# A change to a kernel

A Trainium2 kernel in raw Bass. Each change is traced through the code before it is run; then its result is given, and at the end why.

## The inputs

From the reference program:

~~~python
kernel_name = 'mk_prb_d1_jaxref_r8_3b51a7'
_drawn_inputs = setup_inputs
def setup_inputs(seed: int=0):
    np.random.seed(seed)
    _w = jnp.asarray
    def _L0_attn_setup():
        import jax, jax.numpy as jnp
        import numpy as np
        B, S, D, H = (2, 256, 256, 16)
        HD = D // H
        key = jax.random.key(seed)
        ks = jax.random.split(key, 5)
        scale = 0.02
        return {'hidden_states': jax.random.normal(ks[0], (B, S, D), dtype=jnp.float32), 'Wqkv_w': jax.random.normal(ks[1], (3 * D, D), dtype=jnp.float32) * scale, 'Wqkv_b': jax.random.normal(ks[2], (3 * D,), dtype=jnp.float32) * scale, 'out_w': jax.random.normal(ks[3], (D, D), dtype=jnp.float32) * scale, 'out_b': jax.random.normal(ks[4], (D,), dtype=jnp.float32) * scale}
    _L0_attn_in = _L0_attn_setup()
    def _L0_ffn_setup():
        import jax, jax.numpy as jnp
        import numpy as np
        CAP_FACTOR = 1.25
        MIN_CAPACITY = 4
        def _capacity(num_tokens, num_experts):
            cap = int(np.floor(CAP_FACTOR * num_tokens / num_experts))
            cap += cap % 2
            return max(cap, MIN_CAPACITY)
        key = jax.random.key(seed)
        k1, k2, k3, k4 = jax.random.split(key, 4)
        B, S, H, I, E = (4, 256, 256, 1024, 8)
        inputs = jax.random.normal(k1, (B, S, H), dtype=jnp.float32)
        gate_weight = jax.random.normal(k2, (E, H), dtype=jnp.float32) * np.sqrt(0.1 / H)
        wi = jax.random.normal(k3, (E, H, I), dtype=jnp.float32) * np.sqrt(0.1 / H)
        wo = jax.random.normal(k4, (E, I, H), dtype=jnp.float32) * np.sqrt(0.1 / I)
        return {'inputs': inputs, 'gate_weight': gate_weight, 'wi': wi, 'wo': wo}
    _L0_ffn_in = _L0_ffn_setup()
    _d = {'L0_attn_hidden_states': _L0_attn_in['hidden_states'], 'L0_attn_Wqkv_w': _L0_attn_in['Wqkv_w'], 'L0_attn_Wqkv_b': _L0_attn_in['Wqkv_b'], 'L0_attn_out_w': _L0_attn_in['out_w'], 'L0_attn_out_b': _L0_attn_in['out_b'], 'L0_ffn_gate_weight': _L0_ffn_in['gate_weight'], 'L0_ffn_wi': _L0_ffn_in['wi'], 'L0_ffn_wo': _L0_ffn_in['wo']}
    _x0 = _d['L0_attn_hidden_states']
    _d['L0_attn_hidden_states'] = jax.random.normal(jax.random.fold_in(jax.random.key(seed), 1), (4, 512, 256), dtype=_x0.dtype)
    del _x0
    return _d
def setup_inputs(seed=0):
    import zlib
    import numpy as np
    out = dict(_drawn_inputs(seed))
    spreads = {}
    factors = {'L0_attn_Wqkv_w': 8.0,
     'L0_attn_Wqkv_b': 7.451,
     'L0_attn_out_w': 5.837,
     'L0_attn_out_b': 12.34,
     'L0_ffn_gate_weight': 5.624,
     'L0_ffn_wi': 5.288,
     'L0_ffn_wo': 5.146}
    for name, (base, spread) in spreads.items():
        noise = np.random.default_rng([zlib.crc32(name.encode()), seed]).standard_normal(out[name].shape)
        drawn = base * np.exp(spread * noise) if base else spread * noise
        out[name] = jnp.asarray(drawn.astype(out[name].dtype))
    for name, factor in factors.items():
        out[name] = (out[name] * factor).astype(out[name].dtype)
    return out
~~~

## The kernel

This version passes the check below. Parts that the changes do not touch are left out, as marked.

~~~python
from contextlib import ExitStack
import concourse.bass as bass
from concourse import mybir
F32 = mybir.dt.float32
F32R = mybir.dt.float32r
BF16 = mybir.dt.bfloat16
I32 = mybir.dt.int32
ALU = mybir.AluOpType
ACT = mybir.ActivationFunctionType
AX_X = mybir.AxisListType.X
P = 128
Q_TERMS = (0, 0, 1, 1, 0, 2)
K_TERMS = (0, 1, 0, 1, 2, 0)
def before(index, limit):
    return index < limit if isinstance(index, int) else True
def after(index, limit):
    return index > limit if isinstance(index, int) else True
def transformer_block(nc, x_in, wqkv_in, bqkv_in, wo_in, bo_in, gate_in, wi_in, wout_in, out):
    B, S, D = x_in.shape
    T = B * S
    NT = T // P
    TB = S // P
    KT = D // P
    H = 16
    HD = D // H
    E, _, FF = wi_in.shape
    CAP = int(1.25 * T / E)
    CAP += CAP % 2
    FT = FF // P
    HALF = FT // 2
    SLOTS = E * CAP
    EPS = 1e-5
    SCALE = float(HD) ** -0.5
    NTERM = len(Q_TERMS)
    MAX_ROW = NTERM * HD
    ROWS = MAX_ROW + 2
    HG = 4
    GROUPS = B * H // HG
    PAIRS = GROUPS // 2
    GPB = H // HG
    ROW_TILES = [(r, min(P, CAP - r)) for r in range(0, CAP, P)]
    VG = D + E
    QK_TILES = 2 * KT
    RING = 3
    XT_BANKS = (0, 4)
    STACK = H * S
    assert S == 4 * P and D == 2 * P and FT == 8 and len(ROW_TILES) == 3 and GPB == 4 and HG * HD * 2 == P
    ctx = ExitStack()
    with ctx:
        def sem(name):
            return ctx.enter_context(nc.semaphore(name))
        base = (nc.sbuf_base + 31) // 32 * 32
        ARENA = 206 * 1024
        ctx.enter_context(nc.sbuf_tensor("arena", [P, ARENA // 4], F32))
        cursor = [0]
        def place(name, shape, dtype, at=None):
            size = 2 if dtype == BF16 else 4
            for n in shape[1:]:
                size *= n
            size = (size + 31) // 32 * 32
            offset = cursor[0] if at is None else at
            tensor = nc.alloc_sbuf_tensor_at(name, shape, dtype, offset=base + offset)
            if at is None:
                cursor[0] += size
                assert cursor[0] <= ARENA, (name, cursor[0])
            return tensor, offset + size
        def new(name, shape, dtype):
            return place(name, shape, dtype)[0]
# ... lines 69 to 158 left out
        ps = ctx.enter_context(nc.psum_tensor("ps", [P, 8, 512], F32))
        parts_d = nc.dram_tensor("parts_scratch", [B, 2, 3, D, S], BF16).ap()
        xd_d = nc.dram_tensor("slots_scratch", [SLOTS + T, D], F32).ap()
        yd_d = nc.dram_tensor("expert_rows_scratch", [SLOTS, D], F32).ap()
# ... lines 163 to 181 left out
        d_xd0 = sem("d_xd0")
        d_xd, s_xdT, s_xdh, s_xdl = sem("d_xd"), sem("s_xdT"), sem("s_xdh"), sem("s_xdl")
        s_h, s_gelu, s_gh, s_gl = sem("s_h"), sem("s_gelu"), sem("s_gh"), sem("s_gl")
        s_y, s_yT, s_yb, s_yr, d_y = sem("s_y"), sem("s_yT"), sem("s_yb"), sem("s_yr"), sem("d_y")
        d_gather, s_wy, s_comb = sem("d_gather"), sem("s_wy"), sem("s_comb")
        d_stack = sem("d_stack")
        s_vz, s_vslot = sem("s_vz"), sem("s_vslot")
        s_smax, s_red, s_mhi, s_msplit = sem("s_smax"), sem("s_red"), sem("s_mhi"), sem("s_msplit")
        s_mT, s_mev = sem("s_mT"), sem("s_mev")
        d_mrow = [sem("d_mrow0"), sem("d_mrow1")]
# ... lines 192 to 195 left out
        def piece(k, wi_t, wo_t):
            half = k % 2
            if k < 2:
                return wi_t[:, :, half * HALF * P:(half + 1) * HALF * P]
            return wo_t[:, half * HALF:(half + 1) * HALF, :]
        x_tiles = x_in.rearrange("b (t p) d -> b p t d", p=P)
        out_tiles = out.rearrange("b (t p) d -> b p t d", p=P)
        wi_flat = wi_in.rearrange("e (k p) f -> p (e k) f", p=P)
        wout_flat = wout_in.rearrange("e (t p) d -> p (e t) d", p=P)
        N_QK = B * QK_TILES
        def stack_at(pair, is_k):
            p4 = pair % 4
            return p4 * 2 * HG * S + (p4 // 2) * STACK + (STACK if is_k else 0)
        def wait_used(eng, k, e):
            if k < 2:
                eng.wait_ge(s_h, FT * e + HALF * (k + 1))
            else:
                eng.wait_ge(s_yhalf if k == 2 else s_y, e + 1)
        LOADS_W, LOADS_SMALL = 4, 1
        STACK_LOADS = 2 * NTERM + 1
        block = ctx.enter_context(nc.Block())
        @block.sync
        def _(sp):
            for b in range(B):
                sp.dma_start(acc[:, b * TB:(b + 1) * TB, :], x_tiles[b]).then_inc(d_x[b], 16)
            def load_piece(k, e):
                if after(e, 0):
                    sp.wait_ge(w_lo[k], e)
                if k < 2:
                    src = wi_flat[:, bass.ds(e * KT, KT), (k % 2) * HALF * P:(k % 2 + 1) * HALF * P]
                else:
                    src = wout_flat[:, bass.ds(e * FT + (k % 2) * HALF, HALF), :]
                sp.dma_start(piece(k, raw_wi, raw_wo), src).then_inc(d_raw[k], 16)
            def load_rows(e):
                sp.wait_ge(s_xdT, e)
                sp.dma_start(xd[:, 0:2, :], xd_d[bass.ds(e * CAP, 2 * P), :].rearrange("(t p) d -> p t d", p=P)
                             ).then_inc(d_xd, 16)
                sp.dma_start(xd[0:CAP - 2 * P, 2, :], xd_d[bass.ds(e * CAP + 2 * P, CAP - 2 * P), :]).then_inc(d_xd, 16)
            def store_rows(e):
                sp.wait_ge(s_yr, 2 * e + 2)
                sp.dma_start(yd_d[bass.ds(e * CAP, 2 * P), :].rearrange("(t p) d -> p t d", p=P), y_rows[:, 0:2, :]
                             ).then_inc(d_y, 16)
                sp.dma_start(yd_d[bass.ds(e * CAP + 2 * P, CAP - 2 * P), :], y_rows[0:CAP - 2 * P, 2, :]).then_inc(d_y, 16)
            def load_stack(b):
                for which, terms in enumerate((Q_TERMS, K_TERMS)):
                    for r, part in enumerate(terms):
                        at = (b % 2) * 2 * STACK + which * STACK
                        dst = stack[r * HD:(r + 1) * HD, at:at + STACK].rearrange("p (h s) -> p h s", s=S)
                        src = parts_d[b, which, part].rearrange("(h d) s -> d h s", d=HD)
                        sp.dma_start(dst, src).then_inc(d_stack, 16)
                at = (b % 2) * 2 * STACK + STACK
                sp.dma_start(stack[MAX_ROW:ROWS, at:at + STACK].rearrange("r (n c) -> r n c", c=P),
                             onesb[0:2, :].unsqueeze(1).to_broadcast([2, STACK // P, P])).then_inc(d_stack, 16)
            sp.wait_ge(d_x[B - 1], 16)
            for k in (0, 1, 2, 3):
                load_piece(k, 0)
            for n in range(N_QK):
                b, m = divmod(n, QK_TILES)
                sp.wait_ge(s_lo, n + 1)
                dst = parts_d[b, m // KT].rearrange("c (m p) s -> p c m s", p=P)[:, :, m % KT, :]
                sp.dma_start(dst, parts[:, n % RING, :, :]).then_inc(d_parts[n % RING], 16)
            load_piece(0, 1)
            load_piece(1, 1)
            load_rows(1)
            for n in range(RING):
                sp.wait_ge(d_parts[n], 16 * ((N_QK - n + RING - 1) // RING))
            load_stack(0)
            def expert(e):
                if before(e, E - 2):
                    load_rows(e + 2)
                if after(e, 0):
                    store_rows(e - 1)
                if before(e, E - 1):
                    load_piece(2, e + 1)
                    load_piece(3, e + 1)
                if before(e, E - 2):
                    load_piece(0, e + 2)
                    load_piece(1, e + 2)
            expert(0)
            with sp.Fori(1, E - 2) as e:
                expert(e)
            expert(E - 2)
            expert(E - 1)
            store_rows(E - 1)
            wait_used(sp, 3, E - 1)
            sp.wait_ge(d_stack, 16 * STACK_LOADS)
            load_stack(1)
            def load_max(g, hg):
                sp.wait_ge(s_mev, g + 1)
                at = (g // GPB % 2) * 2 * STACK + hg * HG * S
                for r in range(2):
                    dst = stack[MAX_ROW + r:MAX_ROW + r + 1, at:at + HG * S].rearrange("r (c t) -> r c t", t=P)
                    sp.dma_start(dst, mrow[16 * r:16 * r + 16, g % 2, :]).then_inc(d_mrow[g % 2], 16)
            load_max(0, 0)
            for b in range(B):
                for hg in range(GPB):
                    g = GPB * b + hg + 1
                    if g < GROUPS:
                        load_max(g, g % GPB)
                    if hg == 3 and b + 2 < B:
                        sp.wait_ge(s_exp, 16 * GPB * (b + 1) + 2)
                        sp.wait_ge(d_stack, 16 * STACK_LOADS * (b + 2))
                        load_stack(b + 2)
                    if hg == 2 and b > 0:
                        sp.wait_ge(s_acc, GPB * b + 2)
                        sp.dma_start(out_tiles[b - 1], acc[:, (b - 1) * TB:b * TB, :]).then_inc(d_out, 16)
            sp.wait_ge(s_acc, GPB * B + 2)
            sp.dma_start(out_tiles[B - 1], acc[:, (B - 1) * TB:, :]).then_inc(d_out, 16)
            sp.wait_ge(d_out, 16 * B)
        @block.gpsimd
        def _(pool):
            pool.memset(ident[:], 0.0).then_inc(s_pool, 1)
            pool.memset(identb[:], 0.0).then_inc(s_pool, 1)
            pool.memset(earlier[:], 1.0).then_inc(s_pool, 1)
            pool.wait_ge(s_pool, 3)
            for m in (ident, identb):
                pool.affine_select(out=m[:], in_=m[:], compare_op=ALU.not_equal, fill=1.0, base=0,
                                   pattern=[[-1, P]], channel_multiplier=1).then_inc(s_const, 1)
            pool.affine_select(out=earlier[:], in_=earlier[:], compare_op=ALU.is_gt, fill=0.0, base=0,
                               pattern=[[1, P]], channel_multiplier=-1).then_inc(s_const, 1)
            pool.memset(onesb[:], 1.0).then_inc(s_const, 1)
            pool.memset(zeros[:], 0.0).then_inc(s_pool, 1)
            for e in range(E):
                pool.memset(descend[:, e:e + 1], float(E - e)).then_inc(s_const, 1)
                pool.memset(starts[:, e:e + 1], float(e * CAP)).then_inc(s_const, 1)
            pool.iota(m_i[:], [[1, NT * E]], base=0, channel_multiplier=-1).then_inc(s_const, 1)
            pool.iota(dump_i[:], [[P, NT]], base=SLOTS, channel_multiplier=1).then_inc(s_const, 1)
            pool.wait_ge(s_pool, 4)
            pool.wait_ge(d_x[B - 1], 16)
            per = SLOTS // P
            pool.dma_start(xd_d[0:SLOTS, :].rearrange("(p r) d -> p r d", r=per),
                           zeros[:, :].unsqueeze(1).to_broadcast([P, per, D])).then_inc(d_zero, 16)
            pool.wait_ge(s_wTh, 6)
            pool.memset(bvb[:], 1.0).then_inc(s_pool, 1)
            pool.wait_ge(s_pool, 5)
            for kt in range(KT):
                pool.tensor_scalar(bvb[:, kt, :], bvb[:, kt, :], b_cols[:, QK_TILES + kt:QK_TILES + kt + 1], None, ALU.mult).then_inc(s_bvb, 1)
            pool.wait_ge(s_bvb, KT)
            pool.tensor_copy(bvb_h[:], bvb[:]).then_inc(s_bvb, 1)
            pool.wait_ge(s_bvb, KT + 1)
            pool.tensor_tensor(bvb_l[:], bvb[:], bvb_h[:].bitcast(F32), ALU.subtract).then_inc(s_bvb, 1)
            pool.wait_ge(d_zero, 16)
            pool.wait_ge(s_index, 1)
            for t in range(NT):
                pool.indirect_dma_start(out=xd_d, out_offset=bass.IndirectOffsetOnAxis(ap=to_slot[:, t:t + 1], axis=0),
                                        in_=xn[:, t, :], in_offset=None).then_inc(d_scatter, 16)
            def split_low(k, e):
                pool.wait_ge(w_hi[k], e + 1)
                pool.tensor_tensor(piece(k, wi_l, wo_l), piece(k, raw_wi, raw_wo), piece(k, wi_h, wo_h).bitcast(F32),
                                   ALU.subtract).then_inc(w_lo[k], 1)
            pool.wait_ge(d_scatter, 16 * NT)
            pool.dma_start(xd[:, 0:2, :], xd_d[0:2 * P, :].rearrange("(t p) d -> p t d", p=P)).then_inc(d_xd0, 16)
            pool.dma_start(xd[0:CAP - 2 * P, 2, :], xd_d[2 * P:CAP, :]).then_inc(d_xd0, 16)
            split_low(2, 0)
            def expert(e):
                split_low(3, e)
                if before(e, E - 1):
                    split_low(2, e + 1)
            with pool.Fori(0, E - 1) as e:
                expert(e)
            expert(E - 1)
            pool.wait_ge(s_bias, 1)
            for b in range(B):
                t0 = b * TB
                pool.tensor_tensor(acc[:, t0:t0 + TB, :], acc[:, t0:t0 + TB, :],
                                   bias[:, :].unsqueeze(1).to_broadcast([P, TB, D]), ALU.add).then_inc(s_xb, 1)
            pool.wait_ge(s_qk, N_QK)
            pool.wait_ge(s_bias, 1)
            pool.memset(vslot[:], 0.0).then_inc(s_vz, 1)
            pool.wait_ge(s_vz, 1)
            pool.memset(vslot[:, :, :, :, HD:HD + 1], 1.0).then_inc(s_vz, 1)
            def copy_v(pair, u):
                g = 2 * pair + u
                if after(g, 1):
                    pool.wait_ge(s_pv, TB * g - TB)
                src = vg[:, bass.ds(pair // 2 * TB, TB), bass.ds(pair % 2 * 2 * HG * HD + u * HG * HD, HG * HD)]
                pool.tensor_copy(vslot[:, u, :, :, 0:HD], src.rearrange("p t (j c) -> p t j c", j=HG)
                                 ).then_inc(s_vslot, 1)
# ... lines 374 to 394 left out
        def _(act):
# ... lines 396 to 400 left out
            def weight_banks():
                for kt in range(KT):
                    yield wT_h[:, kt, 0:512], ps[:, 2 + kt, :]
                for kt in range(KT):
                    yield wT_h[:, kt, 512:512 + VG], ps[:, 4 + kt, 0:VG]
                yield woT_h[:], ps[:, 6, :].rearrange("p (k d) -> p k d", k=KT)
                yield b_cols[:], ps[:, 7, 0:3 * KT]
            def root(b):
                act.wait_ge(s_var, b + 1)
                act.activation(vare[:, b, :], vare[:, b, :], ACT.Sqrt).then_inc(s_root, 1)
# ... lines 411 to 415 left out
            def split_high(k, e):
                act.wait_ge(d_raw[k], 16 * e + 16)
                if after(e, 0):
                    wait_used(act, k, e - 1)
                act.activation(piece(k, wi_h, wo_h), piece(k, raw_wi, raw_wo), ACT.Copy).then_inc(w_hi[k], 1)
# ... lines 421 to 431 left out
            def middle_part(n):
                act.wait_ge(s_r, n + 1)
                act.activation(parts[:, n % RING, 1, :], qkr[:, n % 2, :], ACT.Copy).then_inc(s_mid, 1)
# ... lines 435 to 450 left out
            def rows_high(e):
                act.wait_ge(s_xdT, e + 1)
                if after(e, 0):
                    wait_used(act, 1, e - 1)
                act.activation(xdT_h[:], ps[:, 4:6, 0:CAP], ACT.Copy).then_inc(s_xdh, 1)
            def turn_max(g, u):
                act.wait_ge(s_mT, g + 1)
                act.activation(mrow[:, u, :], ps[0:32, 7, 0:P // 2].bitcast(BF16), ACT.Copy).then_inc(s_mev, 1)
            def gelu(e, i):
                n = FT * e + i
                act.wait_ge(s_h, n + 1)
                if after(n, 1):
                    act.wait_ge(s_gl, n - 1)
                act.activation(g32[:, i % 2, :], ps[:, i % 2, 0:CAP], ACT.Gelu).then_inc(s_gelu, 1)
            def expert(e):
                for i in range(FT):
                    gelu(e, i)
                    if i == 1:
                        split_high(3, e)
                    if i == 5 and before(e, E - 1):
                        split_high(0, e + 1)
                if before(e, E - 1):
                    split_high(1, e + 1)
                    rows_high(e + 1)
                    split_high(2, e + 1)
                else:
                    turn_max(0, 0)
                act.wait_ge(s_y, e + 1)
                if after(e, 0):
                    act.wait_ge(s_yb, e)
                act.activation(yT[:], ps[:, 2:4, 0:CAP], ACT.Copy).then_inc(s_yT, 1)
# ... lines 482 to 486 left out
            def take_out(g, u):
                act.wait_ge(s_pv, TB * g + TB)
                if after(g, 1):
                    act.wait_ge(s_pt, g - 1)
                act.activation(poT[:, u, :], ps[:, 6, :], ACT.Copy).then_inc(s_po, 1)
            def context_high(q):
                act.wait_ge(s_cT, q + 1)
                act.activation(ctxT_h[:], ps[:, 7, :], ACT.Copy).then_inc(s_cTh, 1)
            def group(p, u):
                g = 2 * p + u
                for st in range(TB):
                    if after(g, 0):
                        act.wait_ge(s_pv, TB * g + st + 1 - TB)
                    for j in range(HG):
                        n = 16 * g + HG * st + j
                        act.wait_ge(s_st, n + 1)
                        act.activation(probs[:, st, j, :], ps[:, 4 + j % 2, :], ACT.Exp, scale=SCALE
                                       ).then_inc(s_exp, 1)
                    if st == 0 and after(g, 0):
                        take_out(g - 1, 1 - u)
                    if st == 1 and (u == 0 or before(p, PAIRS - 1)):
                        turn_max(g + 1, 1 - u)
                if u == 0 and after(p, 0):
                    context_high(p - 1)
            act.sem_inc(s_exp, 2)
# ... lines 512 to 523 left out
        def _(dve):
            ln, route = [0], [0]
            def chain(counter, semaphore, instruction):
                instruction.then_inc(semaphore, 1)
                counter[0] += 1
                dve.wait_ge(semaphore, counter[0])
            def statistics(b):
                dve.wait_ge(d_x[b], 16)
                for t in range(TB):
                    last = dve.bn_stats(stats[:, t, :], acc[:, b * TB + t, :])
                chain(ln, s_ln, last)
                for t in range(TB):
                    last = dve.bn_aggr(mv[:, b, t, :], stats[:, t, :])
                chain(ln, s_ln, last)
                dve.tensor_scalar(vare[:, b, :], mv[:, b, :, 1], EPS, None, ALU.add).then_inc(s_var, 1)
            def normalise_tokens(b):
                dve.wait_ge(s_root, b + 1)
                chain(ln, s_ln, dve.reciprocal(rstd[:, b, :], vare[:, b, :]))
                for t in range(TB):
                    last = dve.tensor_scalar(xn[:, b * TB + t, :], acc[:, b * TB + t, :], mv[:, b, t, 0:1],
                                             rstd[:, b, t:t + 1], ALU.subtract, ALU.mult)
                last.then_inc(s_xn, 1)
            def weight_banks():
                for kt in range(KT):
                    yield wT_l[:, kt, 0:512], ps[:, 2 + kt, :], wT_h[:, kt, 0:512]
                for kt in range(KT):
                    yield wT_l[:, kt, 512:512 + VG], ps[:, 4 + kt, 0:VG], wT_h[:, kt, 512:512 + VG]
                yield woT_l[:], ps[:, 6, :].rearrange("p (k d) -> p k d", k=KT), woT_h[:]
# ... lines 552 to 576 left out
            def per_tile(column):
                return column[:].unsqueeze(2).to_broadcast([P, NT, E])
            def per_expert(row):
                return row[:, :].unsqueeze(1).to_broadcast([P, NT, E])
# ... lines 581 to 599 left out
                                                           op0=ALU.is_lt, op1=ALU.mult))
            dve.tensor_tensor(to_slot[:], c_d[:], dump[:], ALU.add).then_inc(s_index, 1)
            def weights_of_tokens():
                chain(route, s_route, dve.tensor_scalar(keep[:], c_b[:], float(CAP), None, ALU.is_lt))
                dve.tensor_tensor(from_slot[:], c_c[:], keep[:], ALU.mult).then_inc(s_index, 1)
                dve.wait_ge(s_exp8, 1)
                chain(route, s_route, dve.tensor_reduce(c_a[:], t_b[:], AX_X, ALU.add))
                chain(route, s_route, dve.reciprocal(weight[:], c_a[:]))
                dve.tensor_tensor(weight[:], weight[:], keep[:], ALU.mult).then_inc(s_index, 1)
            def split_low(k, e):
                dve.wait_ge(w_hi[k], e + 1)
                dve.tensor_tensor(piece(k, wi_l, wo_l), piece(k, raw_wi, raw_wo), piece(k, wi_h, wo_h).bitcast(F32),
                                  ALU.subtract).then_inc(w_lo[k], 1)
            def low_part(n):
                dve.wait_ge(s_mid, n + 1)
                dve.tensor_tensor(parts[:, n % RING, 2, :], qkr[:, n % 2, :], parts[:, n % RING, 1, :], ALU.subtract
                                  ).then_inc(s_lo, 1)
            for n in range(N_QK):
                dve.wait_ge(s_qkf, n + 1)
                if n % 2 == 0:
                    if n >= RING:
                        dve.wait_ge(d_parts[n % RING], 16 * (n // RING))
                    dve.tensor_copy(parts[:, n % RING, 0, :], qkf[:, n % 2, :]).then_inc(s_hi_even, 1)
                dve.wait_ge(s_hi_odd if n % 2 else s_hi_even, n // 2 + 1)
                if n >= 2:
                    dve.wait_ge(s_lo, n - 1)
                dve.tensor_tensor(qkr[:, n % 2, :], qkf[:, n % 2, :], parts[:, n % RING, 0, :], ALU.subtract
                                  ).then_inc(s_r, 1)
                if n:
                    low_part(n - 1)
                if n in (12, 14):
                    split_low(n // 2 - 6, 0)
            low_part(N_QK - 1)
            weights_of_tokens()
            def reduce_max(g, u, c):
                dve.wait_ge(s_smax, 8 * g + c + 1)
                col = c // 2 * TB + c % 2 * 2
                dve.tensor_reduce(negm[:, u, col:col + 2], ps[:, 2 * (c % 2):2 * (c % 2) + 2, :], AX_X, ALU.max,
                                  negate=True).then_inc(s_red, 1)
            def split_max(g, u):
                dve.wait_ge(s_red, 8 * g + 8)
                if after(g, 1):
                    dve.wait_ge(s_mT, g - 1)
                dve.tensor_copy(mpart[:, u, 0, :], negm[:, u, :]).then_inc(s_mhi, 1)
                dve.wait_ge(s_mhi, g + 1)
                dve.tensor_tensor(mpart[:, u, 1, :], negm[:, u, :], mpart[:, u, 0, :], ALU.subtract
                                  ).then_inc(s_msplit, 1)
            def first_max(e, half):
                dve.wait_ge(s_smax, 2 * e + half + 1)
                dve.tensor_reduce(negm[:].rearrange("p u c -> p (u c)")[:, bass.ds(e * TB + 2 * half, 2)], ps[:, 4:6, :], AX_X, ALU.max, negate=True
                                  ).then_inc(s_red, 1)
            def rows_low(e):
                dve.wait_ge(s_xdh, e + 1)
                dve.tensor_tensor(xdT_l[:], ps[:, 4:6, 0:CAP], xdT_h[:].bitcast(F32), ALU.subtract
                                  ).then_inc(s_xdl, 1)
            def rows_back(e):
                dve.wait_ge(s_yb, e + 1)
                if after(e, 0):
                    dve.wait_ge(d_y, 32 * e)
                dve.tensor_copy(y_rows[:, 0:2, :], ps[:, 6, :].rearrange("p (t d) -> p t d", d=D)).then_inc(s_yr, 1)
                dve.tensor_copy(y_rows[0:CAP - 2 * P, 2, :], ps[0:CAP - 2 * P, 7, 0:D]).then_inc(s_yr, 1)
            def expert(e):
                for i in range(FT):
                    n = FT * e + i
                    dve.wait_ge(s_gelu, n + 1)
                    if i % HALF == 0 and after(e, 0):
                        wait_used(dve, 2 + i // HALF, e - 1)
                    dve.tensor_copy(gh[:, i, :], g32[:, i % 2, :]).then_inc(s_gh, 1)
                    dve.wait_ge(s_gh, n + 1)
                    dve.tensor_tensor(gl[:, i, :], g32[:, i % 2, :], gh[:, i, :].bitcast(F32), ALU.subtract
                                      ).then_inc(s_gl, 1)
                    if i in (1, 4):
                        first_max(e, i // 4)
                    if i == 3 and after(e, 0):
                        rows_back(e - 1)
                    if i == 6 and before(e, E - 1):
                        split_low(0, e + 1)
                if before(e, E - 1):
                    split_low(1, e + 1)
                    rows_low(e + 1)
            rows_low(0)
            expert(0)
            with dve.Fori(1, E - 1) as e:
                expert(e)
            split_max(0, 0)
            expert(E - 1)
            rows_back(E - 1)
            dve.sem_inc(s_acc, 2)
            def normalise(g, u):
                dve.wait_ge(s_pt, g + 1)
                rows = ps[:, 7, :].rearrange("p (i j c) -> p i j c", i=TB, j=HG)
                dve.reciprocal(rsum[:, u], rows[:, :, :, HD]).then_inc(s_rs, 1)
                dve.wait_ge(s_rs, g + 1)
                dst = ctx_sb[:, :, u * HG * HD:(u + 1) * HG * HD].rearrange("p i (j c) -> p i j c", j=HG)
                dve.tensor_tensor(dst, rows[:, :, :, 0:HD], rsum[:, u].unsqueeze(3).to_broadcast([P, TB, HG, HD]),
                                  ALU.mult).then_inc(s_ctx, 1)
            def context_low(q):
                dve.wait_ge(s_cTh, q + 1)
                dve.tensor_tensor(ctxT_l[:], ps[:, 7, :], ctxT_h[:].bitcast(F32), ALU.subtract).then_inc(s_cTl, 1)
            def accumulate(q, half):
                dve.wait_ge(s_op, 2 * q + half + 1)
                tiles = acc[:, bass.ds(q // 2 * TB + 2 * half, 2), :]
                dve.tensor_tensor(tiles, ps[:, 7, :].rearrange("p (i d) -> p i d", i=2), tiles, ALU.add
                                  ).then_inc(s_acc, 1)
            def group(p, u):
                g = 2 * p + u
                more = before(p, PAIRS - 1)
                for st in range(TB):
                    if more:
                        reduce_max(g + 2, u, 2 * st)
                        reduce_max(g + 2, u, 2 * st + 1)
                    if st == 0 and u == 1 and after(p, 0):
                        accumulate(p - 1, 0)
                    if st == 2 and after(g, 0):
                        normalise(g - 1, 1 - u)
                if more:
                    split_max(g + 2, u)
                if u == 0 and after(p, 0):
                    context_low(p - 1)
                if u == 1 and after(p, 0):
                    accumulate(p - 1, 1)
            split_max(1, 1)
            group(0, 0)
            group(0, 1)
            dve.wait_ge(s_comb, B)
            with dve.Fori(1, PAIRS - 1) as p:
                group(p, 0)
                group(p, 1)
            group(PAIRS - 1, 0)
            group(PAIRS - 1, 1)
            normalise(GROUPS - 1, 1)
            context_low(PAIRS - 1)
            accumulate(PAIRS - 1, 0)
            accumulate(PAIRS - 1, 1)
        @block.tensor
        def _(pe):
            pe.wait_ge(s_const, 4)
            pe.wait_ge(d_w, 16 * LOADS_W)
            def turn(dst, src, identity):
                return pe.transpose(dst, src, identity)
            def product(dst, w_parts, x_parts, first, last):
                (wh, wl), (xh, xl) = w_parts, x_parts
                pe.matmul(dst, wh, xh, start=first, stop=False)
                pe.matmul(dst, wl, xh, start=False, stop=False)
                return pe.matmul(dst, wh, xl, start=False, stop=last)
            for kt in range(KT):
                k = slice(kt * P, (kt + 1) * P)
                for m in range(4):
                    last = turn(ps[:, 2 + kt, m * P:(m + 1) * P], w_rows[:, m, k], ident[:])
                last.then_inc(s_wT, 1)
            for kt in range(KT):
                k = slice(kt * P, (kt + 1) * P)
                for m in range(2):
                    turn(ps[:, 4 + kt, m * P:(m + 1) * P], w_rows[:, 4 + m, k], ident[:])
                turn(ps[:, 4 + kt, 2 * P:2 * P + E], gate_rows[:, k], ident[0:E, 0:E]).then_inc(s_wT, 1)
            for kt in range(KT):
                for m in range(KT):
                    last = turn(ps[:, 6, kt * D + m * P:kt * D + (m + 1) * P], wo_rows[:, m, kt * P:(kt + 1) * P], ident[:])
            last.then_inc(s_wT, 1)
            turn(ps[:, 7, 0:3 * KT], b_rows[:], ident[0:3 * KT, 0:3 * KT]).then_inc(s_wT, 1)
            def turn_tokens(b):
                pe.wait_ge(s_xn, b + 1)
                if b >= 2:
                    pe.wait_ge(s_xTl, b - 1)
                for kt in range(KT):
                    for t in range(TB):
                        last = turn(ps[:, XT_BANKS[b % 2] + kt, t * P:(t + 1) * P], xn[:, b * TB + t, kt * P:(kt + 1) * P], ident[:])
                last.then_inc(s_xT, 1)
            turn_tokens(0)
            pe.wait_ge(s_wTl, 5)
            turn_tokens(1)
            for b in range(B):
                pe.wait_ge(s_xTl, b + 1)
                if b and b + 1 < B:
                    turn_tokens(b + 1)
                for i in range(TB):
                    t = b * TB + i
                    if t >= 2:
                        pe.wait_ge(s_vg, t - 1)
                    for kt in range(KT):
                        col = slice(i * P, (i + 1) * P)
                        last = product(ps[:, 2 + t % 2, 0:VG], (xT_h[:, b, kt, col], xT_l[:, b, kt, col]),
                                       (wT_h[:, kt, 2 * D:], wT_l[:, kt, 2 * D:]), kt == 0, kt == KT - 1)
                    last.then_inc(s_v, 1)
            pe.wait_ge(s_bvb, KT + 2)
            for kt in range(KT):
                last = product(ps[:, 7, 0:D], (bvb_h[:, kt, :], bvb_l[:, kt, :]),
                               (woT_h[:, kt, :], woT_l[:, kt, :]), kt == 0, kt == KT - 1)
            last.then_inc(s_bvp, 1)
            hot = onehb[:].rearrange("p t e -> p (t e)")
            def count():
                pe.wait_ge(s_oneh, 1)
                pe.matmul(ps[:, 6, 256:256 + P], hot, onesb[:], start=True, stop=True).then_inc(s_count, 1)
            def rank():
                pe.wait_ge(s_countb, 1)
                pe.wait_ge(s_mask, 5)
                pe.matmul(ps[:, 6, 0:NT * E], earlier[:], hot, start=True, stop=False)
                pe.matmul(ps[:, 6, 0:NT * E], countsb[:], tiles_before[:], start=False, stop=True).then_inc(s_rank, 1)
            for n in range(N_QK):
                b, m = divmod(n, QK_TILES)
                if n == 1:
                    count()
                if n == 2:
                    rank()
                if n >= 2:
                    pe.wait_ge(s_qkf, n - 1)
                elif n == 0:
                    pe.wait_ge(s_xTl, B)
                for kt in range(KT):
                    col = slice(m * P, (m + 1) * P)
                    last = product(ps[:, 4 + n % 2, :], (wT_h[:, kt, col], wT_l[:, kt, col]),
                                   (xT_h[:, b, kt, :], xT_l[:, b, kt, :]), kt == 0, kt == KT - 1)
                last.then_inc(s_qk, 1)
            def turn_max(g, u):
                pe.wait_ge(s_msplit, g + 1)
                turn(ps[0:2 * HG * TB, 7, 0:P // 2].bitcast(BF16), mpart[:, u].rearrange("p r c -> p (r c)"), identb[:]
                     ).then_inc(s_mT, 1)
            def first_max(e, half):
                if after(e, 0) or half:
                    pe.wait_ge(s_red, 2 * e + half)
                for i in range(2):
                    last = pe.matmul(ps[:, 4 + i, :], stack[0:MAX_ROW, bass.ds(e * S + (2 * half + i) * P, P)],
                                     stack[0:MAX_ROW, bass.ds(e * S + STACK, S)], start=True, stop=True)
                last.then_inc(s_smax, 1)
            def turn_rows(e):
                if after(e, 0):
                    pe.wait_ge(d_xd, 32 * e)
                else:
                    pe.wait_ge(d_xd0, 32)
                if after(e, 0):
                    pe.wait_ge(s_red, 2 * e)
                for kt in range(KT):
                    for r, (at, rows) in enumerate(ROW_TILES):
                        last = turn(ps[:, 4 + kt, at:at + rows], xd[0:rows, r, kt * P:(kt + 1) * P], ident[0:rows, 0:rows])
                last.then_inc(s_xdT, 1)
            def turn_back(e):
                pe.wait_ge(s_yT, e + 1)
                if after(e, 0):
                    pe.wait_ge(s_yr, 2 * e)
                for r, (at, rows) in enumerate(ROW_TILES):
                    for kt in range(KT):
                        to = r % 2 * D + kt * P
                        last = turn(ps[0:rows, 6 + r // 2, to:to + P], yT[:, kt, at:at + rows], ident[:])
                last.then_inc(s_yb, 1)
            def expert(e):
                for i in range(FT):
                    n = FT * e + i
                    if i % HALF == 0:
                        pe.wait_ge(w_lo[i // HALF], e + 1)
                    if i == 0:
                        pe.wait_ge(s_xdl, e + 1)
                    if after(n, 1):
                        pe.wait_ge(s_gelu, n - 1)
                    for kt in range(KT):
                        col = slice(i * P, (i + 1) * P)
                        last = product(ps[:, i % 2, 0:CAP], (wi_h[:, kt, col], wi_l[:, kt, col]),
                                       (xdT_h[:, kt, :], xdT_l[:, kt, :]), kt == 0, kt == KT - 1)
                    last.then_inc(s_h, 1)
                    if i in (1, 3):
                        if not after(e, 0):
                            pe.wait_ge(d_stack, 16 * STACK_LOADS)
                        first_max(e, i // 3)
                    if i == 6 and not before(e, E - 1):
                        pe.wait_ge(s_yr, 2 * E - 2)
                        turn_max(0, 0)
                    if i == 2 and after(e, 0):
                        turn_back(e - 1)
                    if i == 5 and before(e, E - 1):
                        turn_rows(e + 1)
                if after(e, 0):
                    pe.wait_ge(s_yT, e)
                for i in range(FT):
                    if i % HALF == 0:
                        pe.wait_ge(w_lo[2 + i // HALF], e + 1)
                    pe.wait_ge(s_gl, FT * e + i + 1)
                    for m in range(KT):
                        col = slice(m * P, (m + 1) * P)
                        last = product(ps[:, 2 + m, 0:CAP], (wo_h[:, i, col], wo_l[:, i, col]),
                                       (gh[:, i, :], gl[:, i, :]), i == 0, i == FT - 1)
                    if i == HALF - 1:
                        last.then_inc(s_yhalf, 1)
                last.then_inc(s_y, 1)
            pe.wait_ge(s_qkf, N_QK)
            pe.wait_ge(s_vg, NT)
            turn_rows(0)
            expert(0)
            with pe.Fori(1, E - 1) as e:
                expert(e)
            expert(E - 1)
            pe.wait_ge(s_mev, 1)
            turn_back(E - 1)
            pe.wait_ge(s_gelu, FT * E)
            pe.wait_ge(s_yT, E)
            pe.wait_ge(s_red, 2 * E)
            pe.wait_ge(s_yr, 2 * E)
            woT_hf, woT_lf = (m[:].rearrange("p k d -> p (k d)") for m in (woT_h, woT_l))
            def max_scores(p, u, c):
                n = 8 * (2 * p + u) + c
                if after(n, 1):
                    pe.wait_ge(s_red, n - 1)
                at = (u * HG + c // 2) * S
                for i in range(2):
                    col = at + (c % 2 * 2 + i) * P
                    last = pe.matmul(ps[:, 2 * (c % 2) + i, :], stack[0:MAX_ROW, bass.ds(stack_at(p, False) + col, P)],
                                     stack[0:MAX_ROW, bass.ds(stack_at(p, True) + at, S)], start=True, stop=True)
                last.then_inc(s_smax, 1)
            def scores(p, u, st, j):
                n = 16 * (2 * p + u) + HG * st + j
                pe.wait_ge(s_exp, n + 1)
                at = (u * HG + j) * S
                pe.matmul(ps[:, 4 + j % 2, :], stack[0:ROWS, bass.ds(stack_at(p, True) + at + st * P, P)],
                          stack[0:ROWS, bass.ds(stack_at(p, False) + at, S)], start=True, stop=True).then_inc(s_st, 1)
            def weigh(g, u, st):
                pe.wait_ge(s_exp, 16 * g + HG * st + HG + 2)
                if st == 0:
                    pe.wait_ge(s_vslot, g + 1)
                    if after(g, 0):
                        pe.wait_ge(s_po, g)
                for j in range(HG):
                    last = pe.matmul(ps[32 * j:32 * j + 32, 6, :], vslot[:, u, st, j, :], probs[:, st, j, :],
                                     start=(st == 0), stop=(st == TB - 1))
                last.then_inc(s_pv, 1)
            def turn_out(g, u):
                pe.wait_ge(s_po, g + 1)
                for i in range(TB):
                    last = turn(ps[:, 7, i * P:(i + 1) * P], poT[:, u, i * P:(i + 1) * P], ident[:])
                last.then_inc(s_pt, 1)
            def turn_context(q):
                pe.wait_ge(s_ctx, 2 * q + 2)
                for i in range(TB):
                    last = turn(ps[:, 7, i * P:(i + 1) * P], ctx_sb[:, i, :], ident[:])
                last.then_inc(s_cT, 1)
            def project(q, half):
                rows = bass.ds(q % 2 * D, D)
                for i in range(2):
                    col = slice((2 * half + i) * P, (2 * half + i + 1) * P)
                    last = product(ps[:, 7, i * D:(i + 1) * D], (ctxT_h[:, col], ctxT_l[:, col]),
                                   (woT_hf[:, rows], woT_lf[:, rows]), True, True)
                last.then_inc(s_op, 1)
            def group(p, u):
                g = 2 * p + u
                more = before(p, PAIRS - 1)
                if more and u == 0:
                    pe.wait_ge(d_stack, 16 * STACK_LOADS * ((p + 1) // 2 + 1))
                pe.wait_ge(d_mrow[u], 32 * p + 32)
                for st in range(TB):
                    for j in range(HG):
                        scores(p, u, st, j)
                        if j % 2 and more:
                            max_scores(p + 1, u, 2 * st + j // 2)
                        if j == 1:
                            if st:
                                weigh(g, u, st - 1)
                            elif after(g, 0):
                                weigh(g - 1, 1 - u, TB - 1)
                    if st == 0 and u == 1 and after(p, 0):
                        pe.wait_ge(s_cTh, p)
                        pe.wait_ge(s_cTl, p)
                        project(p - 1, 0)
                    if st == 1 and (u == 0 or more):
                        pe.wait_ge(s_mev, g + 1)
                        if after(g, 1):
# ... lines 962 to 964 left out
                        turn_max(g + 1, 1 - u)
                    if st == 2 and after(g, 0):
                        if u == 0 or more:
                            pe.wait_ge(s_mev, g + 2)
                        else:
                            pe.wait_ge(s_acc, 2 * p + 1)
                        turn_out(g - 1, 1 - u)
                    if st == 3 and u == 0 and after(p, 0):
                        turn_context(p - 1)
                    if st == 3 and u == 1 and after(p, 0):
                        pe.wait_ge(s_ctx, g)
                        project(p - 1, 1)
# ... lines 977 to 992 left out
_INS = ["L0_attn_hidden_states", "L0_attn_Wqkv_w", "L0_attn_Wqkv_b", "L0_attn_out_w", "L0_attn_out_b",
        "L0_ffn_gate_weight", "L0_ffn_wi", "L0_ffn_wo"]
def kernel(**inputs):
# ... lines 996 to 1001 left out
    for name in _INS:
        a = _np.ascontiguousarray(inputs[name])
        arrays[f"in_{name}"] = a
        args.append(nc.dram_tensor(f"in_{name}", a.shape, _mybir.dt.from_np(a.dtype), kind="ExternalInput").ap())
    shape = arrays["in_" + _INS[0]].shape
    args.append(nc.dram_tensor("out_0", shape, _mybir.dt.float32, kind="ExternalOutput").ap())
# ... lines 1008 to 1011 left out
~~~

## The check

Each version is built for the chip and then run in the instruction-level simulator with its race detector on. The run must end, and the outputs must be finite and agree with the reference within bounds. A version can fail by a data race, a semaphore race, a deadlock, NaN or inf, wrong values, a read of memory that it has not written, or a refusal by the build. The simulator fills memory that was never written with NaN and refuses most reads of bytes that still belong to an earlier tile.

## Change 1, to the kernel above

~~~diff
--- before.py
+++ after.py
@@ -276,10 +276,6 @@
                 expert(e)
             expert(E - 2)
             expert(E - 1)
-            store_rows(E - 1)
-            wait_used(sp, 3, E - 1)
-            sp.wait_ge(d_stack, 16 * STACK_LOADS)
-            load_stack(1)
             def load_max(g, hg):
                 sp.wait_ge(s_mev, g + 1)
                 at = (g // GPB % 2) * 2 * STACK + hg * HG * S
@@ -287,11 +283,16 @@
                     dst = stack[MAX_ROW + r:MAX_ROW + r + 1, at:at + HG * S].rearrange("r (c t) -> r c t", t=P)
                     sp.dma_start(dst, mrow[16 * r:16 * r + 16, g % 2, :]).then_inc(d_mrow[g % 2], 16)
             load_max(0, 0)
+            store_rows(E - 1)
             for b in range(B):
                 for hg in range(GPB):
                     g = GPB * b + hg + 1
                     if g < GROUPS:
                         load_max(g, g % GPB)
+                    if g == 1:
+                        wait_used(sp, 3, E - 1)
+                        sp.wait_ge(d_stack, 16 * STACK_LOADS)
+                        load_stack(1)
                     if hg == 3 and b + 2 < B:
                         sp.wait_ge(s_exp, 16 * GPB * (b + 1) + 2)
                         sp.wait_ge(d_stack, 16 * STACK_LOADS * (b + 2))
@@ -668,8 +669,6 @@
                     dve.wait_ge(s_gh, n + 1)
                     dve.tensor_tensor(gl[:, i, :], g32[:, i % 2, :], gh[:, i, :].bitcast(F32), ALU.subtract
                                       ).then_inc(s_gl, 1)
-                    if i in (1, 4):
-                        first_max(e, i // 4)
                     if i == 3 and after(e, 0):
                         rows_back(e - 1)
                     if i == 6 and before(e, E - 1):
@@ -677,6 +676,8 @@
                 if before(e, E - 1):
                     split_low(1, e + 1)
                     rows_low(e + 1)
+                first_max(e, 0)
+                first_max(e, 1)
             rows_low(0)
             expert(0)
             with dve.Fori(1, E - 1) as e:
@@ -815,8 +816,10 @@
                 turn(ps[0:2 * HG * TB, 7, 0:P // 2].bitcast(BF16), mpart[:, u].rearrange("p r c -> p (r c)"), identb[:]
                      ).then_inc(s_mT, 1)
             def first_max(e, half):
-                if after(e, 0) or half:
-                    pe.wait_ge(s_red, 2 * e + half)
+                if half:
+                    pe.wait_ge(s_red, 2 * e + 1)
+                elif before(e, E - 1):
+                    pe.wait_ge(s_xdl, e + 2)
                 for i in range(2):
                     last = pe.matmul(ps[:, 4 + i, :], stack[0:MAX_ROW, bass.ds(e * S + (2 * half + i) * P, P)],
                                      stack[0:MAX_ROW, bass.ds(e * S + STACK, S)], start=True, stop=True)
@@ -826,8 +829,10 @@
                     pe.wait_ge(d_xd, 32 * e)
                 else:
                     pe.wait_ge(d_xd0, 32)
-                if after(e, 0):
-                    pe.wait_ge(s_red, 2 * e)
+                if after(e, 1):
+                    pe.wait_ge(s_red, 2 * e - 2)
+                elif after(e, 0):
+                    pe.wait_ge(s_xdl, 1)
                 for kt in range(KT):
                     for r, (at, rows) in enumerate(ROW_TILES):
                         last = turn(ps[:, 4 + kt, at:at + rows], xd[0:rows, r, kt * P:(kt + 1) * P], ident[0:rows, 0:rows])
@@ -855,10 +860,6 @@
                         last = product(ps[:, i % 2, 0:CAP], (wi_h[:, kt, col], wi_l[:, kt, col]),
                                        (xdT_h[:, kt, :], xdT_l[:, kt, :]), kt == 0, kt == KT - 1)
                     last.then_inc(s_h, 1)
-                    if i in (1, 3):
-                        if not after(e, 0):
-                            pe.wait_ge(d_stack, 16 * STACK_LOADS)
-                        first_max(e, i // 3)
                     if i == 6 and not before(e, E - 1):
                         pe.wait_ge(s_yr, 2 * E - 2)
                         turn_max(0, 0)
@@ -878,6 +879,10 @@
                                        (gh[:, i, :], gl[:, i, :]), i == 0, i == FT - 1)
                     if i == HALF - 1:
                         last.then_inc(s_yhalf, 1)
+                    if i in (3, 6):
+                        if not after(e, 0) and i == 3:
+                            pe.wait_ge(d_stack, 16 * STACK_LOADS)
+                        first_max(e, i // 6)
                 last.then_inc(s_y, 1)
             pe.wait_ge(s_qkf, N_QK)
             pe.wait_ge(s_vg, NT)
~~~

### Trace

1. Hunks in order.
 - SP, first: `store_rows(E - 1)`, `wait_used(sp, 3, E - 1)`, the `d_stack` wait and `load_stack(1)` leave their place before `load_max`. They touch y_rows, yd_d, the second half of `stack`, `d_y`, `d_stack`.
 - SP, second: `store_rows(E - 1)` now follows `load_max(0, 0)`. The rest sits under `if g == 1`, after `load_max(1, 1)`.
 - DVE `expert`: `first_max(e, 0/1)` (reads banks 4 and 5, writes negm, increments `s_red`) moves from i = 1 and 4 to the end, after `rows_low(e + 1)`.
 - PE `first_max`: half 1 waits `s_red` 2e+1. Half 0 waits `s_xdl` e+2 only when e < 7.
 - PE `turn_rows`: waits `s_red` 2e-2 for e > 1, `s_xdl` 1 for e = 1.
 - PE `expert`: the `first_max` calls move from the first loop (i = 1, 3) to the second (i = 3, 6), together with the e = 0 `d_stack` wait.

2. Constants: T = 2048, E = 8, CAP = 320, FT = 8, TB = 4, B = 4, GROUPS = 16, PAIRS = 8, STACK = 8192, MAX_ROW = 96, ROWS = 98, STACK_LOADS = 13. Allocation lines are left out, so aliasing is judged only through the printed accesses.

3. Banks 4 and 5, e = 0. `turn_rows(0)` fills them after `s_qkf` and `s_vg`. ACT `rows_high(0)` and DVE `rows_low(0)` read, giving `s_xdl` 1. PE waits `pe.wait_ge(s_xdl, e + 1)` at i = 0. At i = 5, `turn_rows(1)` has the integer 1: `after(1, 1)` is false, so it waits `s_xdl` 1, already met. `rows_low(1)` gives `s_xdl` 2. In the second loop at i = 3, `first_max(0, 0)` waits `s_xdl` 2, so both readers of the turned rows are finished (`rows_low` waits `s_xdh`). At i = 6, `first_max(0, 1)` waits `s_red` 1, the reduce of half 0.

4. Middle trip, e = 3. `turn_rows(4)` waits `s_red` 2*4-2 = 6, the reduces of experts 0 to 2, so half 1 of expert 2 has been read. Then `rows_low(4)` gives `s_xdl` 5; `first_max(3, 0)` waits 5 and half 1 waits `s_red` 7. Inside `Fori` the index is symbolic, so `after` and `before` return True; the range is 1 to 6, for which e+1 > 1 and e < 7 really hold. Both branches agree with the integer meaning.

5. Last trip, e = 7. There is no `turn_rows(8)`, and `first_max(7, 0)` carries no wait of its own: is the reduce of `first_max(6, 1)` still reading banks 4 and 5? That reduce ends DVE `expert(6)`. Before i = 3 of the second loop PE passes `pe.wait_ge(s_gl, FT * e + i + 1)` with value 60, incremented by a DVE subtract of `expert(7)`, queued after that reduce. The Trainium skill's PSUM page calls VectorE's queue strict FIFO and says engine-attached increments fire on completion. Its VectorE page adds that a next op does not start until the pipe empties, except where it is not held. Here dozens of DVE ops, each behind its own wait (`s_gelu`, `s_gh`), lie between. The same form of reliance, one increment on the last of several DVE writes, stands in `normalise_tokens`. `s_gl` 60 therefore closes the overlap, by an indirect wait.

6. Does the change of DVE order form a cycle? PE at i = 3 of e's second loop waits on `rows_low(e + 1)`. DVE gets there after its gl loop, `split_low(0, e + 1)` (needs `w_hi[0]`, `s_h` 8e+4), `split_low(1, e + 1)` (needs `w_hi[1]`, `s_h` 8e+8) and `s_xdh` e+2. ACT performs `split_high(1, e + 1)` and `rows_high(e + 1)` before `split_high(2, e + 1)`; the first two need only first-loop `s_h` values, `s_xdT` e+2 and loads. The load of piece 1 for e+1 is issued by SP in its trip e-1, behind `w_lo` and `s_yr` values of earlier experts. `rows_back(e - 1)` on DVE needs `turn_back(e - 1)` at PE i = 2, already issued. Nothing asks for `s_y` e+1, so no cycle here.

7. The other side: DVE stops at `first_max(e, 0)` for `s_smax` 2e+1. PE reaches it needing `w_lo[2]` e+1 from Pool, `s_yT` e and `s_gl` 8e+4, all produced without that DVE stop. Half 1 needs `s_red` 2e+1, and before it PE i = 4 to 6 need `w_lo[3]` (Pool, ACT i = 1) and gl values already done. `split_high(2, e + 1)` needs `s_yhalf` e+1, attached to the i = 3 product before `first_max`. That closes the second direction.

8. Counts: `s_smax` still reaches 16 and `s_red` 16 in order 2e+half+1. `split_max(0, 0)` stands before `expert(7)`, needing `s_red` 8, while DVE has issued 14. negm columns 4e+2·half are unchanged. `last.then_inc(s_y, 1)` uses `expert`'s own `last`; the one in `first_max` is local. The open accumulation in banks 2 and 3 is not cleared by `start=True` in banks 4 and 5, since the zero region is one bank.

9. Removed `d_stack` wait: at e = 0, second loop i = 3, PE still waits 208 before its first read of `stack`; later experts follow in PE order. Only `load_stack(0)` increments before that, and `load_stack(1)` waits for 208 itself, so the counts do not mix.

10. Could `load_max(0, 0)`, now without `s_y` 8 before it, overwrite something in use? It writes rows 96 and 97 at columns 0 to 2047 of `stack`. `first_max(7, *)` reads rows 0 to 95 at Q columns 3584 to 4095 and K columns 8192+3584 onward. These are disjoint. `load_stack(0)` has owned those columns in rows 0 to 95 since before `expert(0)`. The source mrow is ready at `s_mev` 1, set by ACT in `expert(7)`.

11. SP order: `load_max(0, 0)` waits `s_mev` 1, which needs `turn_max(0, 0)` at PE i = 6 of e = 7 and nothing from SP's later lines. `store_rows(7)` then waits `s_yr` 16 from `rows_back(7)`, after `turn_back(7)`. `load_max(1, 1)` waits `s_mev` 2, from ACT in group (0, 0) at st = 1. PE group (0, 0) needs `d_stack` 208 and `d_mrow[0]` 32, both issued; `max_scores(1, ...)` reads pair 1 at column 4096, batch 0. `weigh` needs Pool's vslot; should Pool's left-out lines wait on `d_y`, the last store is already issued.

12. `load_stack(1)` comes after `load_max(1, 1)`, with `s_y` 8 still ahead of it and `s_yr` 16 earlier on SP. Its first reader is `max_scores(2, ...)` in group (1, 0), behind `d_stack` 16*13*2 = 416. `load_max` for g = 0 to 3 writes the first half; g = 4 writes Q rows 96 and 97 of the second half, which `load_stack(1)` does not write. `load_stack(2)` waits 416. The later load is still ordered before each printed use.

13. Forecast: no unordered access, cycle or miscount is found. The riskiest new access is `first_max(7, 0)` writing banks 4 and 5, closed by `s_gl` 60 behind the reduce of expert 6. The version is expected to pass, with residual doubt in the left-out allocation and Pool lines.

Verdict before the run: it passes the check (chance of passing: 88 in 100).

### Result

The version passed the check.

## Why change 1 passed

A near version deadlocked:

~~~text
DeadlockException: Deadlock detected!
simulate(): machine quiescent with 50 timeline(s) still parked — deadlock:
  core 0 I-1603: parked on SemWait { wait: SyncWait { sync_type: semaphore, id: 163, ant_name: Some("s_gelu"), wait_mode: sem_ge_imm, wait_value: Some(7), wait_reg: None }, receive_overhead_ns: 7 }
  core 0 I-194: parked on SemWait { wait: SyncWait { sync_type: semaphore, id: 159, ant_name: Some("s_xdT"), wait_mode: sem_ge_imm, wait_value: Some(2), wait_reg: None }, receive_overhead_ns: 0 }
[cut]
~~~

From that version to this one:

~~~diff
--- before.py
+++ after.py
@@ -830,6 +830,8 @@
                 else:
                     pe.wait_ge(d_xd0, 32)
-                if after(e, 0):
-                    pe.wait_ge(s_red, 2 * e)
+                if after(e, 1):
+                    pe.wait_ge(s_red, 2 * e - 2)
+                elif after(e, 0):
+                    pe.wait_ge(s_xdl, 1)
                 for kt in range(KT):
                     for r, (at, rows) in enumerate(ROW_TILES):
~~~

The easiest place to break was `turn_rows(e + 1)`, which PE issues at i = 5 of the first loop, while the change moves `first_max(e, ...)` into the second loop of the same trip. Its wait may therefore ask only for the reduces of earlier experts. In the passing version `turn_rows(1)` waits `s_xdl` 1, already met at i = 0. `turn_rows(4)` waits `s_red` 6, which experts 0 to 2 supply.

The near version kept `pe.wait_ge(s_red, 2 * e)`. In `expert(0)` that asks for `s_red` 2, but the matmuls that DVE reduces stand later on the same PE queue, so PE waits on itself. The message fits. PE has issued i = 0 to 5, so `s_gelu` stops at 6, and the wait for 7 is DVE's at i = 6. The wait for `s_xdT` 2 is likely SP's `load_rows(2)`; ACT should already be held at `s_h` 7. The message names no engine and is cut, so that assignment is read from the code.

The weaker wait still protects banks 4 and 5: in `turn_rows(e)`, which PE issues in trip e-1, 2e-2 covers half 1 of expert e-2, and `s_xdl` covers the turned rows. The deciding rule, from the code, is that an in-order queue must not wait for a count which only its own later instructions lead to.

On a chip. No chip run of this version is shown, and a pass in the simulator leaves that open.

The trace in hindsight. Steps 3 and 4 decided it: "it waits `s_xdl` 1, already met" and "`s_red` 2*4-2 = 6" are the waits whose older form hung. Steps 6 and 7 closed the DVE side, although no step said that the old 2e count would stop PE. Recounting 60, 208, 416 and 14 agrees. One detail of step 5 is false: not dozens but nine DVE ops lie between expert 6's last reduce and the subtract that brings `s_gl` to 60, two in `split_max(0, 0)` and seven in `expert(7)`; its conclusion does not depend on that number. The pass settles, for the simulator, the overlap doubt of step 5 about expert 6's reduce. It also settles the doubts of steps 2, 11 and 13, which rested on left-out allocation and Pool lines.

To carry over. When an instruction that a semaphore count depends on is moved later on an in-order queue, recompute every wait for that count which now precedes it on the same queue. Then check that the lowered count still covers the last reader of the shared PSUM banks.
